# A change to a kernel

A Trainium2 kernel in raw Bass. Each change is traced through the code before it is run; then its result is given, and at the end why.

## The inputs

From the reference program:

~~~python
kernel_name = 'mk_perceiver_d1_seqx_r4_973fd2'
~~~

The reference program's inputs, by name, type and shape:

~~~text
x: float32 [16, 64, 512]
ctx_1024: float32 [16, 1601, 256]
L0_xattn_Wq: float32 [512, 512]
L0_xattn_bq: float32 [512]
L0_xattn_Wk: float32 [256, 512]
L0_xattn_bk: float32 [512]
L0_xattn_Wv: float32 [256, 512]
L0_xattn_bv: float32 [512]
L0_xattn_Wkv_dca: float32 [256, 1024]
L0_xattn_bkv_dca: float32 [1024]
L0_xattn_qn_w: float32 [32]
L0_xattn_qn_b: float32 [32]
L0_xattn_kn_w: float32 [32]
L0_xattn_kn_b: float32 [32]
L0_xattn_kn_dca_w: float32 [32]
L0_xattn_kn_dca_b: float32 [32]
L0_xattn_Wo: float32 [512, 512]
L0_xattn_bo: float32 [512]
L0_attn_Wq: float32 [512, 512]
L0_attn_Wk: float32 [512, 128]
L0_attn_Wv: float32 [512, 128]
L0_attn_Wo: float32 [512, 512]
L0_ffn_w_gate_router: float32 [8, 512]
L0_ffn_w_gate_proj: float32 [8, 192, 512]
L0_ffn_w_up_proj: float32 [8, 192, 512]
L0_ffn_w_down_proj: float32 [8, 512, 192]
~~~

## The kernel

This version passes the check below. Parts that the changes do not touch are left out, as marked.

~~~python
from contextlib import ExitStack
import concourse.bass as bass
from concourse import mybir
ALU = mybir.AluOpType
ACT = mybir.ActivationFunctionType
AX_X = mybir.AxisListType.X
F32 = mybir.dt.float32
F32R = mybir.dt.float32r
U32 = mybir.dt.uint32
I32 = mybir.dt.int32
P = 128
B, SQ, D = 16, 64, 512
SK, DC, DCA = 1601, 256, 16
H, HD = 16, 32
# ... lines 15 to 19 left out
CH = -(-SM // P)
# ... lines 21 to 24 left out
GROUPS = H // 4
VW1 = HD + 1
VBUFS = 6
TAIL_ROWS, DCA_ROWS = (0, 64), (DCA_ROW, 0)
TAIL, PROJ, UNITS = LAST, 2 * CH - 1, 2 * CH
GROUP = [[u + CH * half for u in ((2 * n, 2 * n + 1) if n < 5 else (10, 11, 12))] for half in range(2) for n in range(6)]
GR = len(GROUP)
KV = 4
# ... lines 33 to 39 left out
TOK, TOK_S, GAIN, WEIGHT, FIRST, HIGH, RSTD, SHIFT, ROW = range(D, D + 9)
# ... lines 41 to 60 left out
def transposes(pe, bank, src, ident, n=KD):
    for k in range(n):
        last = pe.transpose(bank[:, k * P:(k + 1) * P], src[:, k * P:(k + 1) * P], ident)
# ... lines 64 to 67 left out
        last = pe.matmul(bank, lhs[:, k, :], rhs[:, k, :], start=(k == 0), stop=(k == n - 1))
    return last
def split_product(pe, bank, terms, exact=()):
# ... lines 71 to 74 left out
        last = pe.matmul(bank, lhs, rhs, start=(n == 0), stop=(n == len(todo) - 1))
# ... lines 76 to 98 left out
def prepare(nc, io, g, psum):
    with ExitStack() as ctx:
# ... lines 101 to 145 left out
        with nc.Block() as block:
# ... lines 147 to 171 left out
            def _(act):
# ... lines 173 to 189 left out
                def evac_heads(i, u, dst, w, b):
                    act.wait_ge(s["trq"], done(i, u))
                    nc.scalar.activation(dst, psum[:, 4 + u, :].rearrange("p (k t) -> p k t", k=GROUPS),
# ... lines 193 to 269 left out
            def _(dve):
# ... lines 271 to 295 left out
                def center(w):
                    rows, n = w.shape[0], w.shape[1] // HD
                    sums = msum[:].rearrange("p k h -> p (k h)")[0:rows, 0:n]
# ... lines 299 to 393 left out
            def _(pe):
# ... lines 395 to 413 left out
                def steps(i, heads, more):
                    for u in range(2):
                        project(i, u, not heads and u == 0)
                        if heads:
# ... lines 418 to 449 left out
def score_maxima(nc, io, g, psum):
    K_BANK, TR_BANK, S_BANK, M_BANK = 0, 1, 2, 4
    with ExitStack() as ctx:
# ... lines 453 to 464 left out
        kT = sb("max_kT", [P, GROUPS, P])
# ... lines 466 to 468 left out
        queries = sb("max_q", [P, GROUPS, 4 * SQ])
# ... lines 470 to 482 left out
        with nc.Block() as block:
# ... lines 484 to 499 left out
            def _(pe):
                def chunk(b, c, w):
# ... lines 502 to 511 left out
                    scores(w, kT[:, :, 0:w])
# ... lines 513 to 529 left out
            def _(act):
                def chunk(b, c, w):
# ... lines 532 to 535 left out
                    nc.scalar.activation(kT[:, :, 0:w], psum[:, TR_BANK, :].rearrange("p (g t) -> p g t", g=GROUPS)[:, :, 0:w],
# ... lines 537 to 545 left out
            def _(dve):
                links = s["link"]
                def start(b):
                    nc.vector.memset(queries[:], 0.0).then_inc(s["clear"], 1)
                    dve.wait_ge(s["clear"], b + 1)
                    for i in range(4):
                        rows, at = slice(i * HD, (i + 1) * HD), slice(i * SQ, (i + 1) * SQ)
                        nc.vector.tensor_copy(queries[rows, :, at], g.q[rows, :, bass.ds(b * SQ, SQ)]).then_inc(s["q"], 1)
# ... lines 554 to 588 left out
def cross_attention(nc, io, g, psum):
    K_BANK, V_BANK, TR_BANK, S_BANK, O_BANK = 0, 1, 2, 3, 7
    S_PLACES = (S_BANK, S_BANK + 2, V_BANK)
    with ExitStack() as ctx:
# ... lines 593 to 650 left out
        blocks = [(slice(i * HD, (i + 1) * HD), slice(i % 2 * SQ, (i % 2 + 1) * SQ)) for i in range(4)]
# ... lines 652 to 669 left out
            engine.tensor_tensor(g.ctx[:], g.ctx[:], od[:], ALU.add).then_inc(s["on"], 1)
        with nc.Block() as block:
            @block.sync
            def _(sp):
                def second_values(i, half):
                    rows = slice(DCA_ROWS[half], DCA_ROWS[half] + DCA)
                    sp.wait_ge(s["pv"], unit(i, same_tail((TAIL, UNITS - 1)[half])))
                    sp.dma_start(g.v_last[rows, half, 1, :, 0:HD],
                                 io["vd"][bass.ds(i * (2 * DCA) + half * DCA, DCA), :].rearrange("t (h n) -> t h n", h=H))\
                        .then_inc(s[f"vd{half}"], 16)
# ... lines 680 to 685 left out
                def context(i, half):
                    def free(c):
                        sp.wait_ge(s["yhi"], projected(i, c + CH * (1 - half)))
                        sp.wait_ge(s["ylo"], projected(i, c + CH * (1 - half)))
                    load_context(sp, io, g, i * 2 + (2 - half), free)
# ... lines 691 to 695 left out
                for dst, src in ((g.sa_wq, io["sa_wq"]), (g.sa_wk, io["sa_wk"]), (g.sa_wv, io["sa_wv"]), (g.sa_wo, io["sa_wo"])):
# ... lines 697 to 728 left out
            def _(act):
# ... lines 730 to 746 left out
                def k_evac(i, n):
                    i, n = at(i, n, PROJ)
                    act.wait_ge(s["tr"], projected(i, n))
                    bank = psum[:, TR_BANK, :].rearrange("p (g t) -> p g t", g=GROUPS)
                    if tail(n):
                        for half, first in enumerate(TAIL_ROWS):
                            act.wait_ge(s["sc"], unit(i, same_tail((TAIL, UNITS - 1)[half])))
                            last = nc.scalar.activation(k32[:, 2 + half, :, first:first + LM], bank[:, :, first:first + LM],
# ... lines 755 to 759 left out
                def v_evac(i, n):
# ... lines 761 to 763 left out
                    if tail(n):
                        for half in range(2):
                            rows = slice(half * 64, half * 64 + 64)
                            act.wait_ge(s["pv"], unit(i, same_tail((TAIL, UNITS - 1)[half])))
                            last = nc.scalar.copy(g.v_last[rows, half, 0, :, 0:HD], bank[rows])
# ... lines 769 to 842 left out
                pool.sem_inc(s["on"], 1)
# ... lines 844 to 885 left out
            def _(dve):
# ... lines 887 to 908 left out
                def queries(b, i, u, guarded):
                    dve.wait_ge(s["sc"], unit(i, u))
                    for rows, cols in blocks:
                        nc.vector.tensor_copy(g.qbd[rows, :, cols], g.q[rows, :, bass.ds(b * SQ, SQ)]).then_inc(s["qb"], 1)
# ... lines 913 to 915 left out
                def second_keys(i, half):
                    first = DCA_ROWS[half]
                    dve.wait_ge(s["sc"], unit(i, same_tail((TAIL, UNITS - 1)[half])))
                    nc.vector.tensor_copy(k32[:, 2 + half, :, first:first + DCA],
                                          g.kd[:, :, bass.ds(i * (2 * DCA) + half * DCA, DCA)]).then_inc(s["kd"], 1)
# ... lines 921 to 970 left out
            def _(pe):
# ... lines 972 to 992 left out
                def scores(i, u, j, guarded, values_done=None, turned_done=None):
# ... lines 994 to 1008 left out
                    out = [[psum[:, bank + a, n * P:(n + 1) * P] for a in range(2)] for n in range(GROUPS)]
                    if guarded:
                        for n in range(GROUPS):
# ... lines 1012 to 1015 left out
                    for n in range(GROUPS):
                        for a in range(2):
                            rows = slice(a * 2 * HD, (a + 1) * 2 * HD)
                            last = pe.matmul(out[n][a], k32[rows, k_buf(u), n, :], g.qbd[rows, n, :],
                                             start=not guarded, stop=True, skip_group_check=True)
                    last.then_inc(s["sc"], 1)
                def weighted(i, u, latest):
                    half = u // CH
                    pe.wait_ge(s["ex"], unit(i, u))
                    pe.wait_ge(s["ve"], projected(i, latest if tail(u) else u))
                    if column(u) == 0:
                        pe.wait_ge(s["oe"], i * 2 + (half + 1))
                    if tail(u):
                        pe.wait_ge(s[f"vd{half}"], i * 16 + 16)
                    for n in range(2 if tail(u) else 1):
                        for p in range(PAIRS):
                            for j in range(2):
                                h = 2 * p + j
                                v = g.v_last[:, half, n, h, :] if tail(u) else g.v[:, (u - half) % VBUFS, h, :]
# ... lines 1035 to 1109 left out
        c, at = self.consts, P
        self.before = c[:, 0:P]
# ... lines 1112 to 1119 left out
        self.sums = sb("sums", [P, E_])
# ... lines 1121 to 1132 left out
        self.both = sb("both", [P, R, 2, E_])
# ... lines 1134 to 1158 left out
        last = pe.matmul(psum[:, ROUTE, LOGITS:LOGITS + E_], r.ones[:], r.wr[:, k, :], start=(k == 0), stop=(k == KD - 1))
# ... lines 1160 to 1177 left out
    bank = psum[:, ROUTE, RANKS:RANKS + 3 * E_]
# ... lines 1179 to 1213 left out
        last = nc.vector.bn_aggr(r.mv[:, i, u, :], r.st[:, i, u, :])
# ... lines 1215 to 1225 left out
    nc.vector.tensor_scalar(r.sums[:], psum[:, ROUTE, LOGITS:LOGITS + E_], -1.0, None, ALU.mult).then_inc(r.s["sums"], 1)
# ... lines 1227 to 1233 left out
        last = nc.vector.scalar_tensor_tensor(out=r.logits[:, i, u], in0=r.sums[:], scalar=r.mv[:, i, u, 0:1],
                                              in1=psum[:, ROUTE, LOGITS + u * E_:LOGITS + (u + 1) * E_],
                                              op0=ALU.mult, op1=ALU.add)
# ... lines 1237 to 1241 left out
        last = nc.vector.max(out=r.top[:, i, u, :], in_=r.logits[:, i, u, :])
    r.link(dve, last)
    for u in range(2):
        last = nc.vector.max_index(out=r.idx[:, i, u, :], in_max=r.top[:, i, u, :], in_values=r.logits[:, i, u, :])
# ... lines 1246 to 1249 left out
        last = nc.vector.tensor_tensor(r.pick[:, i, n], r.ids.unsqueeze(1).to_broadcast([P, 2, E_]),
                                       spread(r.chosen[:, i, :, n], E_), ALU.is_equal)
    r.link(dve, last)
    nc.vector.tensor_tensor(r.both[:, i], r.pick[:, i, 0], r.pick[:, i, 1], ALU.add).then_inc(r.s["both"], 1)
# ... lines 1254 to 1266 left out
    bank = psum[:, ROUTE, RANKS:RANKS + 3 * E_]
# ... lines 1268 to 1271 left out
        last = nc.vector.tensor_tensor(r.found[:, n], r.pick[:, i, n], r.rank[:, i], ALU.mult)
# ... lines 1273 to 1296 left out
def self_attention(nc, io, g, psum):
    VW = HD + 1
    OP, TR, QB, KB, SB, PB = 0, 1, 2, 3, 4, 6
    r, R = g.route, ROUNDS
    with ExitStack() as ctx:
# ... lines 1302 to 1304 left out
        wo, wq, wk, wv, wo2, mask = g.wo, g.sa_wq, g.sa_wk, g.sa_wv, g.sa_wo, g.mask
# ... lines 1306 to 1309 left out
        qT = sb("sa_qT", [P, 2, GROUPS, P])
        kT = sb("sa_kT", [P, 2, 2, KV, SQ])
        vv = sb("sa_v", [P, 2, 2, KV, 2, VW])
# ... lines 1313 to 1328 left out
        with nc.Block() as block:
# ... lines 1330 to 1338 left out
            def _(pool):
                nc.gpsimd.memset(vv[:], 0.0).then_inc(s["zero"], 1)
                nc.gpsimd.memset(kT[:], 0.0).then_inc(s["set"], 1)
                pool.wait_ge(s["zero"], 1)
                for b in range(2):
                    pool.wait_ge(s["set"], b + 1)
                    nc.gpsimd.memset(vv[b * SQ:(b + 1) * SQ, :, :, :, b, HD].rearrange("p u j v -> p (u j) v"), 1.0).then_inc(s["set"], 1)
# ... lines 1346 to 1350 left out
            def _(act):
# ... lines 1352 to 1365 left out
                def qv_evac(i, u):
                    act.wait_ge(s["qp"], done(i, u))
                    act.wait_ge(s["sp"], before(i, u))
                    nc.scalar.copy(qT[:, u], psum[:, QB, :].rearrange("p (g t) -> p g t", g=GROUPS)).then_inc(s["qe"], 1)
                    act.wait_ge(s["vp"], done(i, u))
                    act.wait_ge(s["pv"], before(i, u))
                    bank = psum[:, OP, 0:P].rearrange("p (v d) -> p v d", v=KV)
                    for b in range(2):
                        rows = slice(b * SQ, (b + 1) * SQ)
                        for j in range(2):
                            last = nc.scalar.copy(vv[rows, u, j, :, b, 0:HD], bank[j * SQ:(j + 1) * SQ])
# ... lines 1377 to 1420 left out
            def _(dve):
# ... lines 1422 to 1455 left out
                def keys(i, u):
# ... lines 1457 to 1459 left out
                    for n in range(KV):
                        rows = slice(n * HD, (n + 1) * HD)
                        last = nc.vector.tensor_copy(kT[rows, u, :, n, :], bank[rows])
                    last.then_inc(s["ke"], 1)
                def softmax(i, u):
                    dve.wait_ge(s["sp"], done(i, u))
                    dve.wait_ge(s["ex"], before(i, u))
                    nc.vector.scalar_tensor_tensor(
                        out=sm[:, u], in0=psum[:, SB:SB + 2, :].rearrange("p a (h t) -> p (a h) t", t=SQ), scalar=SCALE,
# ... lines 1469 to 1507 left out
                        keys(i, u)
                    softmax(i, 0)
                    if i:
                        route_logits(nc, g, dve, psum, i - 1)
                    softmax(i, 1)
                    if i:
                        route_top(nc, g, dve, i - 1)
                    if more:
                        residual(i + 1, 0)
                    normalise(i, 0)
                    if more:
                        stats(i + 1, 0)
                        norm(i + 1, 0)
                    normalise(i, 1)
                    if more:
                        first_half(i + 1, 1)
                    if i:
                        route_rows(nc, g, dve, i - 1)
                        route_place(nc, g, dve, psum, i - 1)
                    else:
                        route_sums(nc, g, dve, psum)
                    residual2(i, 0)
                    if more:
                        residual2(i, 1)
                        stats2(i, 0)
                        stats2(i, 1)
                    else:
                        stats2(i, 0)
                        residual2(i, 1)
                rounds(dve, steps)
            @block.tensor
            def _(pe):
                for stage in ("trx", "qp", "kp", "vp", "sp", "pt0", "pt1", "pv", "trc", "op2"):
                    pe.sem_inc(s[stage], 2)
                pe.sem_inc(s["op"], 4)
                def out_product(i, u, half):
                    if half == 0:
                        if u:
                            pe.wait_ge(s["tp"], done(i, 0))
                        else:
                            pe.wait_ge(s["ve"], last_one(i, 0))
                    for k in (2 * half, 2 * half + 1):
                        t = i * 2 + u
                        last = pe.matmul(psum[:, OP, :], g.ctxT[:, k // 2, k % 2, t * P + SQ:(t + 1) * P + SQ], wo[:, k, :],
                                         start=(k == 0), stop=(k == KD - 1))
                    if half:
                        last.then_inc(s["op"], 1)
                def turn_x(i, u):
                    pe.wait_ge(s["xn"], done(i, u))
                    if u:
                        pe.wait_ge(s["xe"], last_one(i, u))
                    else:
                        pe.wait_ge(s["cte"], last_one(i, u))
                    transposes(pe, psum[:, TR, :], xn[:, u, :], g.ident[:]).then_inc(s["trx"], 1)
                def qkv(i, u):
                    pe.wait_ge(s["xe"], done(i, u))
                    if u:
                        pe.wait_ge(s["qe"], last_one(i, u))
                    else:
                        pe.wait_ge(s["pe0"], last_one(i, u))
                    for n in range(GROUPS):
                        for k in range(KD):
                            last = pe.matmul(psum[:, QB, n * P:(n + 1) * P], wq[:, k, n * P:(n + 1) * P], xT[:, u, k, 0:P],
                                             start=(k == 0), stop=(k == KD - 1))
                    last.then_inc(s["qp"], 1)
                    if u:
                        pe.wait_ge(s["ke"], last_one(i, u))
                    else:
                        pe.wait_ge(s["pe1"], last_one(i, u))
                    product(pe, psum[:, KB, 0:P], wk, xT[:, u, :, 0:P]).then_inc(s["kp"], 1)
                    if u:
                        pe.wait_ge(s["ve"], last_one(i, u))
                    else:
                        pe.wait_ge(s["tp"], done(i, 1))
                        pe.wait_ge(s["x2"], last_one(i - 1, 1))
                    product(pe, psum[:, OP, 0:P], xT[:, u], wv[:]).then_inc(s["vp"], 1)
                def scores(i, u):
                    pe.wait_ge(s["qe"], done(i, u))
                    pe.wait_ge(s["ke"], done(i, u))
                    pe.wait_ge(s["sm"], last_one(i, u))
# ... lines 1588 to 1595 stand in the diff
                    for n in range(2):
                        if u:
                            pe.wait_ge(s[f"pe{n}"], last_one(i, u))
                        elif n == 0:
                            pe.wait_ge(s["qe"], done(i, 1))
                        else:
                            pe.wait_ge(s["ke"], done(i, 1))
                        transposes(pe, psum[:, (QB, KB)[n], :],
                                   pr[:, u, 8 * n:8 * n + 8, :].rearrange("p h t -> p (h t)"), g.ident[:]).then_inc(s[f"pt{n}"], 1)
                def weighted(i, u):
                    pe.wait_ge(s["ve"], done(i, u))
                    pe.wait_ge(s["co"], last_one(i, u))
                    if i == 0 and u == 0:
                        pe.wait_ge(s["last_ce"], 1)
                    if u == 0:
                        pe.wait_ge(s["x2"], last_one(i, u))
                    for p in range(PAIRS):
                        if p % 4 == 0:
                            pe.wait_ge(s[f"pe{p // 4}"], done(i, u))
# ... lines 1615 to 1621 stand in the diff
                    if u:
                        pe.wait_ge(s["cte"], last_one(i, u))
                    elif i:
                        pe.wait_ge(r.s["xe"], i * 2)
                    else:
                        pe.wait_ge(s["xe"], done(i, 1))
                    transposes(pe, psum[:, TR, :], co[:, u, :], g.ident[:]).then_inc(s["trc"], 1)
                def out_product2(i, u, more):
                    pe.wait_ge(s["cte"], done(i, u))
                    if u:
                        pe.wait_ge(s["co"], done(i, 1))
                    elif more:
                        pe.wait_ge(s["tp"], done(i + 1, 1))
                    else:
                        pe.wait_ge(s["tp"], done(i, 1))
                    product(pe, psum[:, (OP, PB)[u], :], cT[:, u], wo2[:]).then_inc(s["op2"], 1)
                turn_x(0, 0)
                pe.wait_ge(s["last_on"], 1)
                transposes(pe, psum[:, PB, :], g.ctx[:].rearrange("p q d -> p (q d)"), g.ident[:], 2).then_inc(s["last_ct"], 1)
                turn_x(0, 1)
                def steps(i, more):
                    qkv(i, 0)
                    if i:
                        pe.wait_ge(s["x2"], done(i - 1, 1))
                        pe.wait_ge(s["xe"], done(i, 1))
                        route_turn(g, pe, i - 1, 0, psum[:, TR, :])
                    qkv(i, 1)
                    if i:
                        pe.wait_ge(r.s["xe"], i * 2 - 1)
                        route_turn(g, pe, i - 1, 1, psum[:, TR, :])
                    scores(i, 0)
                    if i:
                        route_product(g, pe, psum, i - 1, 0)
                        route_product(g, pe, psum, i - 1, 1)
                    if more:
                        out_product(i + 1, 0, 0)
                    scores(i, 1)
                    if more:
                        out_product(i + 1, 0, 1)
                    turn_probs(i, 0)
                    if i:
                        pe.wait_ge(r.s["logits"], i)
                    weighted(i, 0)
                    turn_probs(i, 1)
                    if more:
                        out_product(i + 1, 1, 0)
                    weighted(i, 1)
                    turn_out(i, 0)
                    if more:
                        out_product(i + 1, 1, 1)
                    turn_out(i, 1)
                    if i:
                        route_ranks(g, pe, psum, i - 1)
                    else:
                        route_columns(g, pe, psum)
                    out_product2(i, 0, more)
                    if more:
                        turn_x(i + 1, 0)
                    out_product2(i, 1, more)
                    if more:
                        turn_x(i + 1, 1)
                rounds(pe, steps)
def experts(nc, io, g, psum):
    TR, GU, HT, DN = 0, 2, 4, 6
    XB = 5
    with ExitStack() as ctx:
        def sb(name, shape, dt=F32):
            return ctx.enter_context(nc.sbuf_tensor(name, shape, dt))
        s = Sems(nc, ctx, "moe")
        w = ctx.enter_context(nc.sbuf_tensor("experts", [P, E_ * WBLOCK], F32R, side="right"))
        rest = ctx.enter_context(nc.sbuf_tensor("experts_rest", [P, 2, E_ // 2, D], F32R, side="right"))
        r, raws = g.route, [g.raw[:, n, :] for n in range(2)]
        rows = g.flat[:, 0:XB * ROW].rearrange("p (n d) -> p n d", n=XB)
        xn = g.flat[:, XB * ROW:XB * ROW + 2 * D].rearrange("p (n d) -> p n d", n=2)
        x_hi = sb("moe_xhi", [P, 2, KD, P], F32R)
        x_lo = sb("moe_xlo", [P, 2, KD, P], F32R)
        y = r.y
        total_1 = sb("moe_total", [P, D])
        total = [g.flat[:, XB * ROW + 2 * D:XB * ROW + 3 * D], total_1[:]]
        gate = sb("moe_g", [P, 2, F])
# ... lines 1702 to 1716 left out
        last = ROUNDS - 1
# ... lines 1718 to 1721 left out
        with nc.Block() as blk:
            @blk.sync
            def _(sp):
# ... lines 1725 to 1730 left out
                def rows_in(j):
# ... lines 1732 to 1734 left out
                    sp.dma_start(rows[:, j % XB, :], io["slots"][bass.ds(first, P), :]).then_inc(s[f"rows{j % XB}"], 16)
# ... lines 1736 to 1751 left out
            def _(pool):
                route_scatter(nc, io, g, pool, last)
                for j in range(TILES):
# ... lines 1755 to 1763 left out
                    nc.gpsimd.tensor_tensor(total[n], y[:, n, :], rows[:, j % XB, 0:D], ALU.add).then_inc(s["total"], 1)
# ... lines 1765 to 1769 left out
            def _(act):
# ... lines 1771 to 1774 left out
                def x_norm(j):
                    act.wait_ge(s[f"rows{j % XB}"], 16 * (j // XB + 1))
                    if j >= 2:
                        act.wait_ge(s["tr"], j - 1)
                    row = rows[:, j % XB, :]
# ... lines 1780 to 1831 left out
            def _(dve):
# ... lines 1833 to 1838 left out
                def weights(j):
                    dve.wait_ge(s[f"rows{j % XB}"], 16 * (j // XB + 1))
                    row = rows[:, j % XB, :]
# ... lines 1842 to 1952 left out
def build(nc, io):
    with ExitStack() as ctx:
        psum = ctx.enter_context(nc.psum_tensor("psum", [P, 8, 512], F32))
# ... lines 1956 to 1966 left out
        with ExitStack() as out_ctx:
            g.bo = sb(out_ctx, "bo_sb", [P, D])
            g.ctxT = sb(out_ctx, "ctxT", [P, 2, 2, T + SQ])
            g.wo = sb(out_ctx, "xa_wo", [P, KD, D])
            g.sa_wq = sb(out_ctx, "sa_wq", [P, KD, D])
            g.sa_wk = sb(out_ctx, "sa_wk", [P, KD, P])
            g.sa_wv = sb(out_ctx, "sa_wv", [P, KD, P])
            g.mask = sb(out_ctx, "mask", [P, SQ])
            g.sa_wo = sb(out_ctx, "sa_wo", [P, KD, D])
            g.kc = sb(out_ctx, "kc", [P, 3, D])
            g.o_sb = sb(out_ctx, "o_sb", [P, 2, PAIRS, VW1])
            g.rinv = sb(out_ctx, "rinv", [P, 2, PAIRS])
            g.od = sb(out_ctx, "od", [P, PAIRS, HD])
            g.ctx = sb(out_ctx, "ctx_sb", [P, PAIRS, HD])
            g.ln = {name: sb(out_ctx, f"sa_{name}", [P, 2, n]) for name, n in (("st", 6), ("mv", 2), ("rs", 1), ("rlog", 1), ("rseed", 1), ("rtmp", 1))}
            g.landed = [out_ctx.enter_context(nc.semaphore(f"context_{n}")) for n in range(len(LANDING) + 1)]
            with ExitStack() as xa:
                g.guard = sb(xa, "guard", [1, 1], I32)
                g.bk = sb(xa, "bk_sb", [P, D])
                g.wk_hi = sb(xa, "wk_hi", [P, KC, D], F32R)
                g.wk_lo = sb(xa, "wk_lo", [P, KC, D], F32R)
                g.wv_hi = sb(xa, "wv_hi", [P, KC, D], F32R)
                g.wv_lo = sb(xa, "wv_lo", [P, KC, D], F32R)
                g.q = sb(xa, "q_sb", [P, GROUPS, T])
                g.kd = sb(xa, "kd_sb", [P, GROUPS, B * DCA])
                g.y = sb(xa, "y_sb", [P, KC, LAST * P])
                g.y_tail = sb(xa, "y_tail", [P, KC, P])
                g.qbd = sb(xa, "qbd", [P, GROUPS, 2 * SQ])
                g.y_hi = sb(xa, "y_hi", [P, 3, KC, P], F32R)
                g.y_lo = sb(xa, "y_lo", [P, 3, KC, P], F32R)
                g.k32 = sb(xa, "k32", [P, 4, GROUPS, P])
                g.v = sb(xa, "v_sb", [P, VBUFS, H, VW1])
                g.v_last = sb(xa, "v_last", [P, 2, 2, H, VW1])
                prepare(nc, io, g, psum)
                score_maxima(nc, io, g, psum)
                cross_attention(nc, io, g, psum)
            g.route = Route(nc, moe)
            g.raw = moe.enter_context(nc.sbuf_tensor("expert_raw", [P, 2, WHALF], F32, side="right"))
            self_attention(nc, io, g, psum)
        experts(nc, io, g, psum)
def kernel(**inputs):
    import numpy as np
    import concourse.bacc as bacc
    from concourse.bass_utils import run_bass_kernel_spmd
    a = {k: np.asarray(v) for k, v in inputs.items()}
    f32 = np.float32
    G2 = PAIRS // 4
    kv_w = np.concatenate([a["L0_xattn_Wk"], a["L0_xattn_Wv"]], 1).reshape(DC, H, 2, HD)
    kv_b = np.concatenate([a["L0_xattn_bk"], a["L0_xattn_bv"]]).reshape(H, 2, HD)
    dca_w = a["L0_xattn_Wkv_dca"].reshape(DC, 2, D)
    dca_b = a["L0_xattn_bkv_dca"].reshape(2, D)
    def by_pair(v):
        return v.reshape((G2, 4, 2, HD) + v.shape[1:]).swapaxes(1, 2).reshape((KD, P) + v.shape[1:])
    rows = np.arange(P)
    tail_rows = [((rows >= first) & (rows < first + LM)).astype(f32) for first in TAIL_ROWS]
    dca_rows = [((rows >= first) & (rows < first + DCA)).astype(f32) for first in DCA_ROWS]
    cols = np.stack([np.tile(a[f"L0_xattn_{n}"], 4) for n in ("qn_w", "qn_b", "kn_w", "kn_b", "kn_dca_w", "kn_dca_b")]
                    + [tail_rows[0], dca_rows[0], np.full(P, HD * HEAD_EPS, f32), np.full(P, LN_EPS, f32),
                       tail_rows[1], dca_rows[1]], 1)
    context = a["ctx_1024"]
    tails = np.zeros((B // 2, DC, P), f32)
    for half, first in enumerate(TAIL_ROWS):
        tails[:, :, first:first + LM] = context[half::2, LAST * P:SM].transpose(0, 2, 1)
    wd = a["L0_ffn_w_down_proj"].transpose(0, 2, 1)
    gate_up = np.concatenate([a["L0_ffn_w_gate_proj"], a["L0_ffn_w_up_proj"]], 1).transpose(0, 2, 1)
    gate_up = gate_up.reshape(E_, KD, P, 2 * F).swapaxes(1, 2).reshape(E_, P, GATE_UP)
    tokens = np.arange(NT)[None] * P + rows[:, None]
    arrays = {
        "x": a["x"].reshape(T, D),
        "y": context[:, :SM].transpose(0, 2, 1),
        "y_tail": tails,
        "yd": context[:, SM:].transpose(2, 0, 1).reshape(DC, B * DCA),
        "wq": a["L0_xattn_Wq"], "bq": a["L0_xattn_bq"],
        "wk": kv_w[:, :, 0].reshape(DC, D), "wv": kv_w[:, :, 1].reshape(DC, D), "bk": kv_b[:, 0].reshape(D),
        "wkd": dca_w[:, 0], "wvd": dca_w[:, 1], "bkd": dca_b[0],
        "bv": np.concatenate([by_pair(kv_b[:, 1].reshape(D)), by_pair(dca_b[1])], 0).T,
        "wo": by_pair(a["L0_xattn_Wo"]), "bo": a["L0_xattn_bo"],
        "cols": cols,
        "norms": np.concatenate([a[f"L0_xattn_{n}"] for n in ("qn_w", "qn_b", "kn_w", "kn_b", "kn_dca_w", "kn_dca_b")])[None],
        "select": np.stack([np.ones(P), np.zeros(P), tail_rows[0], dca_rows[0], tail_rows[1], dca_rows[1]]).reshape(3, 2, P)
                    .swapaxes(0, 1).reshape(2, 3 * P).astype(f32),
        "ident": np.eye(P, dtype=f32),
# ... lines 2049 to 2055 stand in the diff
        "blank": np.stack([np.concatenate([np.zeros((P, D), f32)] + [np.broadcast_to(v, P)[:, None].astype(f32) for v in
                                           (SPARE + rows, SPARE + (n + 1) * P + rows, 0, 0, -1, -1, 0, 0)], 1)
                           for e in range(E_ + 1) for n in (e % 2 * 2, e % 2 * 2 + 1)]).reshape(E_ + 1, 2 * P, ROW),
        "route": np.concatenate([(rows[:, None] < rows[None]).astype(f32)]
                                + [np.broadcast_to(v, (P, v.shape[-1])).astype(f32) for v in
                                   (np.stack([tokens, tokens + 2 * T], 2).reshape(P, 2 * NT), np.arange(E_), np.arange(E_) * REGION,
                                    np.arange(TILES), np.arange(TILES) * P, np.full(1, T))], 1),
    }
    arrays = {f"in_{k}": np.ascontiguousarray(v) for k, v in arrays.items()}
    nc = bacc.Bacc("TRN2", target_bir_lowering=False, num_devices=1)
    io = {k[3:]: nc.dram_tensor(k, v.shape, F32, kind="ExternalInput").ap() for k, v in arrays.items()}
    io["out"] = nc.dram_tensor("out_dram", (SPARE + 5 * P, D), F32, kind="ExternalOutput").ap()
    io["slots"] = nc.dram_tensor("slots_dram", (SLOT_ROWS, ROW), F32, kind="Internal").ap()
    io["shift"] = nc.dram_tensor("shift_dram", (B, 2 * PAIRS, P), F32, kind="Internal").ap()
    io["vd"] = nc.dram_tensor("vd_dram", (B * DCA, D), F32, kind="Internal").ap()
    build(nc, io)
    r = run_bass_kernel_spmd(nc, [arrays], core_ids=[0])
    return r.results[0]["out_dram"][:T].reshape(B, SQ, D)
~~~

## The check

Each version is built for the chip and then run in the instruction-level simulator with its race detector on. The run must end, and the outputs must be finite and agree with the reference within bounds. A version can fail by a data race, a semaphore race, a deadlock, NaN or inf, wrong values, a read of memory that it has not written, or a refusal by the build. The simulator fills memory that was never written with NaN and refuses most reads of bytes that still belong to an earlier tile.

## Change 1, to the kernel above

~~~diff
--- before.py
+++ after.py
@@ -1588,8 +1588,11 @@
                     for n in range(GROUPS):
                         for j in range(2):
                             rows = slice(j * SQ, (j + 1) * SQ)
-                            out = psum[rows, SB + n // 2, :].rearrange("p (v b t) -> p v b t", v=KV, b=2)[:, :, n % 2, :]
-                            last = pe.matmul(out, qT[:, u, n, rows], kT[:, u, j], start=True, stop=True)
+                            for half in range(2):
+                                dims, heads = slice(half * 2 * HD, (half + 1) * 2 * HD), slice(half * 2, half * 2 + 2)
+                                out = psum[rows, SB + half, :].rearrange("p (v n t) -> p v n t", v=2, n=GROUPS)[:, :, n, :]
+                                last = pe.matmul(out, qT[dims, u, n, rows], kT[dims, u, j, heads],
+                                                 start=True, stop=True)
                     last.then_inc(s["sp"], 1)
                 def turn_probs(i, u):
                     pe.wait_ge(s["ex"], done(i, u))
@@ -1615,7 +1618,7 @@
                         for j in range(2):
                             rows = slice(j * SQ, (j + 1) * SQ)
                             last = pe.matmul(psum[rows, PB + p // 4, (p % 4) * 2 * VW:(p % 4 + 1) * 2 * VW], pT[:, u, p, rows],
-                                             vv[:, u, j, p % 4].rearrange("p b n -> p (b n)"), start=True, stop=True)
+                                             vv[:, u, j, p // 2].rearrange("p b n -> p (b n)"), start=True, stop=True)
                     last.then_inc(s["pv"], 1)
                 def turn_out(i, u):
                     pe.wait_ge(s["co"], done(i, u))
@@ -2049,7 +2052,7 @@
         "mask": np.where(np.arange(SQ)[None] <= rows[:, None] % SQ, 0.0, MASKED).astype(f32),
         "sa_wq": a["L0_attn_Wq"].reshape(D, KV, 4, HD).swapaxes(1, 2).reshape(D, D),
         "sa_wk": a["L0_attn_Wk"], "sa_wv": a["L0_attn_Wv"],
-        "sa_wo": a["L0_attn_Wo"].reshape(KV, 2, 2, HD, D).transpose(1, 0, 2, 3, 4).reshape(D, D),
+        "sa_wo": a["L0_attn_Wo"],
         "wr": a["L0_ffn_w_gate_router"].T,
         "experts": np.concatenate([gate_up, wd[:, 0:P]], 2),
         "wd_rest": np.concatenate([wd[:E_ // 2, P:F], wd[E_ // 2:, P:F]], 1).swapaxes(0, 1),
~~~

### Trace

1. Hunks in order.
 - `scores` in `self_attention`: one matmul per (n, j) becomes two, indexed by `half`. Operands become `qT[dims, u, n, rows]` and `kT[dims, u, j, heads]`. Output goes to bank `SB + half` (4 or 5) viewed as (v=2, n=4, t=64). Semaphore `sp` is untouched.
 - `weighted`: the index into `vv` changes from `p % 4` to `p // 2`.
 - Host array `sa_wo`: the permutation is dropped. `sa_wq` keeps its own.

2. What does partition r of `qT` hold? `sa_wq` is reshaped (D, 4, 4, 32) with axes 1 and 2 swapped, so column block n holds (v, d) for head 4v+n. `qkv` writes block n of QB from `wq[:, k, n*P:(n+1)*P]`. Thus partition 32v+d of `qT[:, u, n]` is head 4v+n. Partitions 0..63 carry v=0,1 and 64..127 carry v=2,3.

3. Does cutting the contraction to 64 rows lose a term? `keys` writes `kT[rows, u, :, n, :]` with rows n*32..n*32+31, and pool has `memset(kT[:], 0.0)`. KV head 0 is nonzero on rows 0..31, head 1 on 32..63, head 2 on 64..95 and head 3 on 96..127. For half=0, rows 0..63 with heads 0:2 contain both nonzero blocks; half=1 takes rows 64..127 with heads 2:4. The omitted rows contributed zeros only, so every product is retained.

4. Shapes: lhsT is [64, 64], rhs is [64, 2, 64], and out is [64, 2, 64] with a v step of 256 elements. First trip n=0, j=0, half=0 writes bank 4, columns 0..63 and 256..319, partitions 0..63. Middle trip n=2, j=0, half=1 writes bank 5, columns 128..191 and 384..447. Last trip n=3, j=1, half=1 writes bank 5, columns 192..255 and 448..511, partitions 64..127. Over n=0..3 each bank is covered exactly once, 512 columns on 128 partitions. Each output stays in one bank.

5. Operand legality: both inputs start at partition 0 or 64 together, and outputs start at 0 or 64. The Trainium skill's TensorE page takes the row tile from the operands' start and the column tile from the output's, at multiples of 32. Tile (64, 64) is legal. Both inputs are F32 in SBUF.

6. Could the two row tiles collide in PSUM? The skill's PSUM page warns that different row tiles writing one bank × quadrant at once raise an error and nothing arbitrates. Here half=0 (row tile 0) writes only bank 4 and half=1 (row tile 64) writes only bank 5. The j loop changes column tile within a bank, which occupies other partitions. The preceding full-row products on PE go to OP=0, TR=1, QB=2, KB=3, PB=6 or PB+1=7, or to the route bank, whose number is left out. `weighted` waits for `r.s["logits"]` before writing PB and PB+1, consistent with a route bank there. No printed writer of banks 4 and 5 in this block uses another row tile.

7. `start=True` clears bits of the bank on its quadrants at every matmul. Could this damage earlier columns? Only bits are cleared, not data, and no matmul here accumulates onto another. Columns are disjoint, so all values remain.

8. Completion: `last` is now the half=1 matmul of n=3, j=1. Does its `sp` increment cover bank 4 as well? TensorE matmuls start and complete in program order, measured for tiled ones too, so the last increment covers all 16. There is still one increment per call: counts for `done(i, u)` hold. `softmax` waits on `sp`; the next `scores` waits on `sm` through `last_one(i, u)` before overwriting. Readiness of `qT` and `kT` is still held by `qe` and `ke`.

9. Head order out of softmax: it reads `psum[:, SB:SB+2, :]` as "p a (h t)". Position a*8+h is now half*8+v'*4+n, which is head 4(2·half+v')+n: natural order. The mask is [P, SQ], the same for every head. The middle of the softmax is left out; the printed operation does not distinguish heads.

10. `turn_probs` turns positions 8n..8n+7, so pair p holds heads 2p and 2p+1. Their KV head is 2p // 4 = p // 2. p=0 uses 0, p=3 uses 1, p=4 uses 2, p=7 uses 3: in range of KV=4, with all `vv` slots filled by `qv_evac`. The old order had pair p = 4a+v, for which `p % 4` was right. `vv` rows b*64.. hold b's own columns, so the two heads remain separate. Output bank `PB + p // 4` and the waits on `pe0`, `pe1` do not move.

11. Does `sa_wo` match? `co` now carries natural head order, and `cT` feeds `product(..., wo2[:])` in 128-row chunks. The old permutation was (a, v, b), matching the old order; natural rows match the new. The old reshape fixes the element count at 512·512. The raw array is [512, 512] in the input list; the sibling `a["L0_attn_Wk"]` goes in raw as 2-D.

12. Names: `dims`, `heads` and `half` are local to `scores` and shadow nothing used afterwards in it. No memory is added.

13. The three hunks form a consistent relabelling: scores layout, value index and output weights agree. The riskiest new access is the pair of row tiles, closed by `psum[rows, SB + half, :]`, which gives each its own bank. Small doubt stays on unseen softmax lines. The forecast is a pass.

Verdict before the run: it passes the check (chance of passing: 93 in 100).

### Result

The version passed the check. It also gave the right result on a Trainium2 chip.

## Why change 1 passed

A near version failed with a data race:

~~~text
PsumBankConflict: PSUM bank conflict (core 0): PE WRITE(psum) and the earlier PE WRITE(psum) both use PSUM bank 4, partitions 0-31, and nothing orders them: the earlier instruction is PE instruction #8663 and engine PE is only synchronized with PE instructions through #8638. PSUM collision: two Tensor Engine matmuls from different row tiles (stationary operands at SBUF partitions 0 and 64, tiling mode 64x64) write the same PSUM bank quadrant (partitions 0-63 and 0-63) without ordering. The PE array runs different row tiles of one tiling mode concurrently; on trn2 this is NRT error 1004 (PSUM_COLLISION) at 4 or more fp32 columns per matmul and silently wrong sums at 1-2 columns.
[cut]
~~~

From that version to this one:

~~~diff
--- before.py
+++ after.py
@@ -1589,8 +1589,8 @@
                         for j in range(2):
                             rows = slice(j * SQ, (j + 1) * SQ)
-                            out = psum[rows, SB + n // 2, :].rearrange("p (v b t) -> p v b t", v=KV, b=2)[:, :, n % 2, :]
                             for half in range(2):
                                 dims, heads = slice(half * 2 * HD, (half + 1) * 2 * HD), slice(half * 2, half * 2 + 2)
-                                last = pe.matmul(out[:, heads], qT[dims, u, n, rows], kT[dims, u, j, heads],
+                                out = psum[rows, SB + half, :].rearrange("p (v n t) -> p v n t", v=2, n=GROUPS)[:, :, n, :]
+                                last = pe.matmul(out, qT[dims, u, n, rows], kT[dims, u, j, heads],
                                                  start=True, stop=True)
                     last.then_inc(s["sp"], 1)
@@ -1619,5 +1619,5 @@
                             rows = slice(j * SQ, (j + 1) * SQ)
                             last = pe.matmul(psum[rows, PB + p // 4, (p % 4) * 2 * VW:(p % 4 + 1) * 2 * VW], pT[:, u, p, rows],
-                                             vv[:, u, j, p % 4].rearrange("p b n -> p (b n)"), start=True, stop=True)
+                                             vv[:, u, j, p // 2].rearrange("p b n -> p (b n)"), start=True, stop=True)
                     last.then_inc(s["pv"], 1)
                 def turn_out(i, u):
@@ -2053,5 +2053,5 @@
         "sa_wq": a["L0_attn_Wq"].reshape(D, KV, 4, HD).swapaxes(1, 2).reshape(D, D),
         "sa_wk": a["L0_attn_Wk"], "sa_wv": a["L0_attn_Wv"],
-        "sa_wo": a["L0_attn_Wo"].reshape(KV, 2, 2, HD, D).transpose(1, 0, 2, 3, 4).reshape(D, D),
+        "sa_wo": a["L0_attn_Wo"],
         "wr": a["L0_ffn_w_gate_router"].T,
         "experts": np.concatenate([gate_up, wd[:, 0:P]], 2),
~~~

The likeliest break is two row tiles of one 64x64 tiling mode writing one PSUM bank. In `scores`, `qT[dims, u, n, rows]` starts at partition 0 for half 0 and 64 for half 1. The message and the PSUM page state the rule: different row tiles of one tiling mode may run concurrently and must not write one bank quadrant unordered.

The near version chose the bank by n, with `psum[rows, SB + n // 2, :]`. For n=0 and n=1 both halves therefore wrote bank 4, at different columns but in the same quadrants. The message reports that case: bank 4, stationary operands at partitions 0 and 64. Its write partitions 0-63 mean j=0, and bank 4 means n is 0 or 1; it does not say which of the two.

Here `psum[rows, SB + half, :]` gives row tile 0 bank 4 only and row tile 64 bank 5 only.

That choice puts the heads in natural order, half*8 + v'*4 + n. The other two differing lines follow from it: `vv[:, u, j, p // 2]` picks the KV head of pair p (heads 2p and 2p+1), and the unpermuted `a["L0_attn_Wo"]` matches the rows.

Splitting the contraction drops nothing, because `kT` is zeroed by `memset(kT[:], 0.0)` and each KV head fills only its own 32 partitions.

The trace in hindsight. The forecast was right. Step 6 decided it: it raised the row-tile collision and closed it with one bank per half. Steps 2, 3, 9 and 10 recount correctly: head 4v+n, zero omitted rows, pair p on KV head p // 2.

Step 6 is false in one place: "`weighted` waits for `r.s["logits"]`". That wait stands in `steps`, before `weighted(i, 0)`, under `if i:`. The conclusion does not rest on it.

Step 6 inferred the route bank from that wait, as its number is left out. Step 9 rested on unseen softmax lines. The pass settles the last of these for this version. It also shows no conflict reported with the route bank.

To carry over. When a full-row matmul is split into contractions that start at different SBUF partitions, check that different row tiles of one tiling mode do not write one PSUM bank quadrant unordered, for example by giving each its own PSUM bank; disjoint columns are not enough. If the new bank choice reorders heads, follow that order through the value index and the output weights.
